# Full layer kernel in raw Bass: layernorm, RoPE attention with an exact row-max pass, one-hot expert FFN, SiLU gate and residual

A Trainium2 kernel in raw Bass, reviewed for correctness before it was run.

## The reference

~~~python
import numpy as np
import jax
import jax.numpy as jnp
def _softmax(x, axis=-1):
    return jax.nn.softmax(x, axis=axis)
def _gelu(x):
    return jax.nn.gelu(x, approximate=True)
def _silu(x):
    return jax.nn.silu(x)
def _sigmoid(x):
    return jax.nn.sigmoid(x)
def _layernorm(x, axis=-1, eps=1e-05):
    m = jnp.mean(x, axis=axis, keepdims=True)
    v = jnp.var(x, axis=axis, keepdims=True)
    return (x - m) / jnp.sqrt(v + eps)
def _scatter_add(tgt, idx, src, axis=0):
    return tgt.at[idx].add(src)
def _segment_sum(src, seg, n):
    return jax.ops.segment_sum(src, seg, n)
kernel_name = 'mk_recurrent_d1_jaxref_r4_ee35cf'
def setup_inputs(seed: int=0):
    np.random.seed(seed)
    _w = jnp.asarray
    def _L0_attn_setup():
        import jax, jax.numpy as jnp
        import numpy as np
        N_HEADS = 16
        ROPE_BASE = 10000.0
        def _rope(x):
            B, L, H, Dh = x.shape
            half = Dh // 2
            inv_freq = 1.0 / ROPE_BASE ** (jnp.arange(0, half, dtype=jnp.float32) / half)
            ang = jnp.arange(L, dtype=jnp.float32)[:, None] * inv_freq[None, :]
            cos = jnp.concatenate([jnp.cos(ang), jnp.cos(ang)], axis=-1).astype(x.dtype)
            sin = jnp.concatenate([jnp.sin(ang), jnp.sin(ang)], axis=-1).astype(x.dtype)
            cos = cos[None, :, None, :]
            sin = sin[None, :, None, :]
            x1, x2 = (x[..., :half], x[..., half:])
            rot = jnp.concatenate([-x2, x1], axis=-1)
            return x * cos + rot * sin
        key = jax.random.key(seed)
        k1, k2, k3 = jax.random.split(key, 3)
        B, L, D = (2, 512, 256)
        x = jax.random.normal(k1, (B, L, D), dtype=jnp.float32)
        w_qkv = jax.random.normal(k2, (3 * D, D), dtype=jnp.float32) * D ** (-0.5)
        w_out = jax.random.normal(k3, (D, D), dtype=jnp.float32) * D ** (-0.5)
        return {'x': x, 'w_qkv': w_qkv, 'w_out': w_out}
    _L0_attn_in = _L0_attn_setup()
    def _L0_ffn_setup():
        import jax, jax.numpy as jnp
        import numpy as np
        B, S, H, E, D = (4, 1024, 256, 8, 64)
        key = jax.random.key(seed)
        k0, k1, k2, k3, k4 = jax.random.split(key, 5)
        scale_h = 1.0 / np.sqrt(H)
        scale_d = 1.0 / np.sqrt(D)
        return {'x': jax.random.normal(k0, (B, S, H), dtype=jnp.float32), 'gate_w': jax.random.normal(k1, (E, H), dtype=jnp.float32) * scale_h, 'wg': jax.random.normal(k2, (E, H, D), dtype=jnp.float32) * scale_h, 'wu': jax.random.normal(k3, (E, H, D), dtype=jnp.float32) * scale_h, 'wd': jax.random.normal(k4, (E, D, H), dtype=jnp.float32) * scale_d}
    _L0_ffn_in = _L0_ffn_setup()
    _d = {'L0_attn_x': _L0_attn_in['x'], 'L0_attn_w_qkv': _L0_attn_in['w_qkv'], 'L0_attn_w_out': _L0_attn_in['w_out'], 'L0_ffn_gate_w': _L0_ffn_in['gate_w'], 'L0_ffn_wg': _L0_ffn_in['wg'], 'L0_ffn_wu': _L0_ffn_in['wu'], 'L0_ffn_wd': _L0_ffn_in['wd']}
    _x0 = _d['L0_attn_x']
    _d['L0_attn_x'] = jax.random.normal(jax.random.fold_in(jax.random.key(seed), 1), (2, 2048, 256), dtype=_x0.dtype)
    del _x0
    return _d
def reference(L0_attn_x, L0_attn_w_qkv, L0_attn_w_out, L0_ffn_gate_w, L0_ffn_wg, L0_ffn_wu, L0_ffn_wd):
    def _L0_attn_ref(x, w_qkv, w_out):
        import jax, jax.numpy as jnp
        import numpy as np
        N_HEADS = 16
        ROPE_BASE = 10000.0
        def _rope(x):
            B, L, H, Dh = x.shape
            half = Dh // 2
            inv_freq = 1.0 / ROPE_BASE ** (jnp.arange(0, half, dtype=jnp.float32) / half)
            ang = jnp.arange(L, dtype=jnp.float32)[:, None] * inv_freq[None, :]
            cos = jnp.concatenate([jnp.cos(ang), jnp.cos(ang)], axis=-1).astype(x.dtype)
            sin = jnp.concatenate([jnp.sin(ang), jnp.sin(ang)], axis=-1).astype(x.dtype)
            cos = cos[None, :, None, :]
            sin = sin[None, :, None, :]
            x1, x2 = (x[..., :half], x[..., half:])
            rot = jnp.concatenate([-x2, x1], axis=-1)
            return x * cos + rot * sin
        B, L, D = x.shape
        H = N_HEADS
        Dh = D // H
        qkv = jnp.einsum('bld,ed->ble', x, w_qkv)
        q, k, v = jnp.split(qkv, 3, axis=-1)
        q = q.reshape(B, L, H, Dh)
        k = k.reshape(B, L, H, Dh)
        v = v.reshape(B, L, H, Dh)
        q = _rope(q)
        k = _rope(k)
        scale = 1.0 / jnp.sqrt(jnp.asarray(Dh, dtype=x.dtype))
        scores = jnp.einsum('blhd,bmhd->bhlm', q, k) * scale
        attn = jax.nn.softmax(scores, axis=-1)
        out = jnp.einsum('bhlm,bmhd->blhd', attn, v).reshape(B, L, D)
        return jnp.einsum('bld,ed->ble', out, w_out)
    def _L0_ffn_ref(x, gate_w, wg, wu, wd):
        import jax, jax.numpy as jnp
        import numpy as np
        B, S, H, E, D = (4, 1024, 256, 8, 64)
        b, s, h = x.shape
        xf = x.reshape(-1, h)
        logits = jnp.einsum('th,eh->te', xf, gate_w)
        expert_idx = jnp.argmax(logits, axis=-1)
        onehot = jax.nn.one_hot(expert_idx, gate_w.shape[0], dtype=x.dtype)
        g = jnp.einsum('th,ehd->etd', xf, wg)
        u = jnp.einsum('th,ehd->etd', xf, wu)
        inter = jnp.square(jax.nn.relu(g)) * u
        inter = inter * onehot.T[:, :, None]
        out = jnp.einsum('etd,edh->th', inter, wd)
        return out.reshape(b, s, h)
    x = L0_attn_x
    xn = _layernorm(x, axis=-1)
    s = _L0_attn_ref(xn, L0_attn_w_qkv, L0_attn_w_out)
    g = _silu(_L0_ffn_ref(xn, L0_ffn_gate_w, L0_ffn_wg, L0_ffn_wu, L0_ffn_wd))
    x = x + s * g
    return x
_drawn_inputs = setup_inputs
def setup_inputs(seed=0):
    import zlib
    import numpy as np
    out = dict(_drawn_inputs(seed))
    spreads = {}
    factors = {}
    for name, (base, spread) in spreads.items():
        noise = np.random.default_rng([zlib.crc32(name.encode()), seed]).standard_normal(out[name].shape)
        drawn = base * np.exp(spread * noise) if base else spread * noise
        out[name] = jnp.asarray(drawn.astype(out[name].dtype))
    for name, factor in factors.items():
        out[name] = (out[name] * factor).astype(out[name].dtype)
    return out
~~~

## The kernel

A first version; none has passed the check yet.

The kernel computes `x + attn(xn) * silu(ffn(xn))` for 4096 tokens in four phases that reuse one SBUF arena. Phase one normalises, projects, rotates and routes, evaluates the experts and spills each rotated q/k value to DRAM as three bf16 parts. A scoring pass then finds each query's exact maximum, and a second pass folds its negative into the score matmul as three extra contraction rows, exponentiates, and accumulates row sum and numerator together. The last phase divides, projects, gates and adds the residual, with all ordering done by explicit semaphores.

~~~python
import concourse.bass as bass
from concourse import mybir
from contextlib import ExitStack
def layer_kernel(nc, x_in, w_in, wout_in, wg_in, wu_in, wd_in, rope_in, ident_in, rank_in, out):
    F32, BF16 = mybir.dt.float32, mybir.dt.bfloat16
    ALU, ACT, AX = mybir.AluOpType, mybir.ActivationFunctionType, mybir.AxisListType
    B, L, D = 2, 2048, 256
    H, DH = 16, 16
    E, DE = 8, 64
    P = 128
    NT = B * L // P
    GT = 4
    NG = NT // GT
    W = GT * P
    KC = D // P
    NX = 4
    EC = E * DE // P
    QK = 2 * D
    VG = D + E
    NPART = 3
    QPARTS = (0, 0, 0, 1, 1, 1, 2)
    KPARTS = (0, 1, 2, 0, 1, 2, 0)
    KR = DH * len(QPARTS)
    KS = KR + NPART
    NM = NPART * 2 * KC
    HM = NM // 2
    NH = B * H
    KB = L // P
    QT = L // W
    SCALE = DH ** -0.5
    EPS = 1e-5
    STORES = QT + 1
    LOADS = 7
    x_v = x_in.rearrange("b (t p) d -> p (b t) d", p=P)
    out_v = out.rearrange("b (t p) d -> p (b t) d", p=P)
    ctx = ExitStack()
    with ctx:
        def sb(name, shape, dt=F32):
            return ctx.enter_context(nc.sbuf_tensor(name, shape, dt))
        def sem(name):
            return ctx.enter_context(nc.semaphore(name))
        parts_d = nc.dram_tensor("parts_d", (NPART, 2, D, B * L), BF16, kind="Internal").ap()
        shift_d = nc.dram_tensor("shift_d", (NPART, NH * L), BF16, kind="Internal").ap()
        onum_d = nc.dram_tensor("onum_d", (B, D, L), F32, kind="Internal").ap()
        orec_d = nc.dram_tensor("orec_d", (B, H, L), F32, kind="Internal").ap()
        x_sb = sb("x_sb", [P, NT, D])
        v_sb = sb("v_sb", [P, NT, D])
        gate = sb("gate", [P, NT, D])
        w_sb = sb("w_sb", [P, KC, QK + VG])
        wg_sb = sb("wg_sb", [P, KC, E * DE])
        wu_sb = sb("wu_sb", [P, KC, E * DE])
        wd_sb = sb("wd_sb", [P, EC, D])
        wo_sb = sb("wo_sb", [P, KC, D])
        rope = sb("rope", [P, NT, 3 * DH // 2])
        ident = sb("ident", [P, P])
        ident_b = sb("ident_b", [P, P], BF16)
        rank = sb("rank", [P, E])
        stats = sb("stats", [P, NT, 6])
        mean = sb("mean", [P, NT])
        rstd = sb("rstd", [P, NT])
        tmp = sb("tmp", [P, 4, NT])
        negm = sb("negm", [P, NH * KB])
        ARENA = 21504
        arena = sb("arena", [P, ARENA])
        at = [0]
        def cut(shape, dt=F32):
            n = 1
            for s in shape:
                n *= s
            words = n * (2 if dt == BF16 else 4) // 4
            flat = arena[:, at[0]:at[0] + words]
            at[0] += words
            assert at[0] <= ARENA
            if dt == BF16:
                flat = flat.bitcast(BF16)
            if len(shape) == 1:
                return flat
            names = "abcd"[:len(shape)]
            return flat.rearrange(f"p ({' '.join(names)}) -> p {' '.join(names)}", **dict(zip(names, shape)))
        xn = [cut([GT, D]) for _ in range(2)]
        xnT = [cut([KC, W]) for _ in range(2)]
        qk_s = [cut([QK]) for _ in range(GT)]
        qk_q = [cut([QK], BF16) for _ in range(GT)]
        ra, rb, rq = cut([QK]), cut([QK]), cut([QK])
        parts = [cut([NPART, QK], BF16) for _ in range(2)]
        pst = cut([NM, W], BF16)
        hid = [cut([W]) for _ in range(2)]
        hid_m = [cut([W]) for _ in range(2)]
        hid_q = [cut([W]) for _ in range(2)]
        inter = cut([EC, W])
        ey = [cut([2, D]) for _ in range(2)]
        choice = cut([GT, E, DE], BF16)
        logit = cut([GT, E])
        hit = cut([GT, E])
        won = cut([GT, E])
        best = cut([GT])
        assert at[0] <= ARENA
        at[0] = 0
        qst = [cut([L], BF16) for _ in range(2)]
        kst = [cut([L], BF16) for _ in range(2)]
        prob = [cut([L]) for _ in range(2)]
        vst = [cut([KB, 32]) for _ in range(2)]
        osb = [cut([W]) for _ in range(2)]
        orc = [cut([W]) for _ in range(2)]
        mpart = cut([NPART, NH * KB], BF16)
        mres = cut([NH * KB])
        mrow = cut([NPART, NH * KB], BF16)
        at[0] = 0
        onum = cut([KC, L])
        orec = cut([KC, L])
        res = [cut([2, D]) for _ in range(2)]
        ps = ctx.enter_context(nc.psum_tensor("ps", [P, 8, 512], F32))
        def bank_b(i):
            return ps[:, i, :].bitcast(BF16)
        x_loaded = [sem(f"x_loaded{i}") for i in range(NX)]
        weights_loaded = sem("weights_loaded")
        stats_done = sem("stats_done")
        dve_step = sem("dve_step")
        var_ready = sem("var_ready")
        std_ready = sem("std_ready")
        xn_ready = sem("xn_ready")
        xt_done = sem("xt_done")
        xt_out = sem("xt_out")
        qkv_done = sem("qkv_done")
        qkv_out = sem("qkv_out")
        rope_done = sem("rope_done")
        pt_done = sem("pt_done")
        pt_out = sem("pt_out")
        parts_stored = sem("parts_stored")
        hit_ready = sem("hit_ready")
        choice_ready = sem("choice_ready")
        g_done = sem("g_done")
        mask_done = sem("mask_done")
        u_done = sem("u_done")
        relu_done = sem("relu_done")
        masked = sem("masked")
        squared = sem("squared")
        inter_ready = sem("inter_ready")
        wd_done = sem("wd_done")
        ey_ready = sem("ey_ready")
        gate_ready = sem("gate_ready")
        consts_ready = sem("consts_ready")
        a_loaded = [sem(f"a_loaded{i}") for i in range(2)]
        a_scored = sem("a_scored")
        a_reduced = [sem(f"a_reduced{i}") for i in range(2)]
        mparts_ready = sem("mparts_ready")
        mt_done = sem("mt_done")
        mrow_ready = sem("mrow_ready")
        shift_stored = sem("shift_stored")
        loaded = [sem(f"loaded{i}") for i in range(2)]
        scored_half = [sem(f"scored_half{i}") for i in range(2)]
        exp_done = [sem(f"exp_done{i}") for i in range(2)]
        pv_done = [sem(f"pv_done{i}") for i in range(2)]
        v_staged = [sem(f"v_staged{i}") for i in range(2)]
        o_out = [sem(f"o_out{i}") for i in range(2)]
        o_stored = [sem(f"o_stored{i}") for i in range(2)]
        end_loaded = sem("end_loaded")
        normed = sem("normed")
        proj_done = sem("proj_done")
        res_ready = [sem(f"res_ready{i}") for i in range(2)]
        res_stored = [sem(f"res_stored{i}") for i in range(2)]
        NW = 8
        NP = NH // 2
        NB2 = KB // 2
        ENDT = KB // 2
        SETUP_STEPS = 8
        block = ctx.enter_context(nc.Block())
        def stack_loads(eng, b, h, s, done, shift_row=None):
            for qk, stack, order in ((0, qst, QPARTS), (1, kst, KPARTS)):
                for i in range(2):
                    dst = stack[s][3 * DH * i:3 * DH * (i + 1), :]
                    if qk == 0:
                        src = parts_d[order[3 * i], qk, bass.ds(h * DH, DH), bass.ds(b * L, L)]
                        src = src.unsqueeze(0).to_broadcast([3, DH, L])
                    else:
                        src = parts_d[:, qk, bass.ds(h * DH, DH), bass.ds(b * L, L)]
                    eng.dma_start(dst, src).then_inc(done, 16)
                src = parts_d[order[6], qk, bass.ds(h * DH, DH), bass.ds(b * L, L)]
                eng.dma_start(stack[s][6 * DH:7 * DH, :], src).then_inc(done, 16)
            if shift_row is not None:
                eng.dma_start(qst[s][KR:KS, :], shift_d[:, bass.ds(shift_row, L)]).then_inc(done, 16)
        @block.sync
        def _(sp):
            n = NT // NX
            for i in range(NX):
                sp.dma_start(x_sb[:, i * n:(i + 1) * n, :], x_v[:, i * n:(i + 1) * n, :]).then_inc(x_loaded[i], 16)
            with sp.Fori(0, NG) as g:
                sp.wait_ge(pt_out, g * (2 * GT) + 2 * GT)
                sp.dma_start(parts_d.rearrange("a k (c p) t -> p (a k c) t", p=P)[:, :, bass.ds(g * W, W)],
                             pst).then_inc(parts_stored, 16)
            sp.wait_ge(parts_stored, 16 * NG)
            sp.wait_ge(gate_ready, 2 * NG)
            sp.wait_ge(consts_ready, 2)
            def a_pair(b, j, s, pi):
                stack_loads(sp, b, j * 2 + s, s, a_loaded[s])
            for s in range(2):
                a_pair(0, 0, s, 0)
            with sp.Fori(1, H // 2) as j:
                for s in range(2):
                    sp.wait_ge(a_scored, (j * 2 + s - 1) * KB)
                    a_pair(0, j, s, j)
            with sp.Fori(0, H // 2) as j:
                for s in range(2):
                    sp.wait_ge(a_scored, (j * 2 + s + H - 1) * KB)
                    a_pair(1, j, s, j)
            sp.wait_ge(mrow_ready, NPART)
            sp.dma_start(shift_d.rearrange("a (c r q) -> r a c q", r=P, q=P),
                         mrow.rearrange("p a (c q) -> p a c q", q=P)).then_inc(shift_stored, 16)
            sp.wait_ge(shift_stored, 16)
            def load(b, j, s, n):
                stack_loads(sp, b, j * 2 + s, s, loaded[s], shift_row=n * L)
            def store(b, j, s, pi):
                sp.wait_ge(o_out[s], pi + 1)
                h = j * 2 + s
                for c in range(QT):
                    sp.dma_start(onum_d[b, bass.ds(h * DH, DH), c * W:(c + 1) * W],
                                 osb[s][32 * c + 1:32 * c + 1 + DH, :]).then_inc(o_stored[s], 16)
                sp.dma_start(orec_d[b, bass.ds(h, 1), :].rearrange("d (c t) -> (d c) t", c=QT),
                             orc[s][0:P:32, :]).then_inc(o_stored[s], 16)
            for s in range(2):
                load(0, 0, s, s)
            with sp.Fori(1, H // 2) as j:
                for s in range(2):
                    sp.wait_ge(scored_half[1], j * (2 * KB) + (s - 1) * KB)
                    load(0, j, s, j * 2 + s)
                    store(0, j - 1, s, j - 1)
            for s in range(2):
                sp.wait_ge(scored_half[1], H * KB + (s - 1) * KB)
                load(1, 0, s, H + s)
                store(0, H // 2 - 1, s, H // 2 - 1)
            with sp.Fori(1, H // 2) as j:
                for s in range(2):
                    sp.wait_ge(scored_half[1], j * (2 * KB) + (H + s - 1) * KB)
                    load(1, j, s, j * 2 + s + H)
                    store(1, j - 1, s, j + (H // 2 - 1))
            for s in range(2):
                store(1, H // 2 - 1, s, NP - 1)
            for s in range(2):
                sp.wait_ge(o_stored[s], 16 * STORES * NP)
            def end_load(b):
                for c in range(KC):
                    sp.dma_start(onum[:, c, :], onum_d[b, c * P:(c + 1) * P, :]).then_inc(end_loaded, 16)
                    src = orec_d[b, c * P // DH:(c + 1) * P // DH, :].unsqueeze(1).to_broadcast([P // DH, DH, L])
                    sp.dma_start(orec[:, c, :], src).then_inc(end_loaded, 16)
            end_load(0)
            sp.wait_ge(proj_done, ENDT)
            end_load(1)
        @block.scalar
        def _(act):
            for dst, src in ((ident, ident_in), (w_sb, w_in), (wg_sb, wg_in), (wu_sb, wu_in), (rope, rope_in),
                             (rank, rank_in), (wd_sb, wd_in), (wo_sb, wout_in)):
                act.dma_start(dst[:], src).then_inc(weights_loaded, 16)
            act.wait_ge(var_ready, 1)
            nc.scalar.activation(tmp[:, 3, :], tmp[:, 2, :], ACT.Sqrt).then_inc(std_ready, 1)
            def xt_copy(n, s):
                for i in range(2):
                    act.wait_ge(xt_done, n * 2 + (i + 1))
                    nc.scalar.copy(xnT[s][:, :, i * 2 * P:(i + 1) * 2 * P],
                                   ps[:, 6 + i, :].rearrange("p (k t) -> p k t", k=KC)).then_inc(xt_out, 1)
            def group(n, s, has_next):
                if True:
                    act.wait_ge(rope_done, n * GT)
                    act.wait_ge(hit_ready, n)
                for j in range(GT):
                    o = 2 * (j % 2)
                    act.wait_ge(qkv_done, n * GT + (j + 1))
                    nc.scalar.copy(qk_s[j], ps[:, o, :])
                    nc.scalar.activation(qk_q[j], ps[:, o, :], ACT.Square)
                    nc.scalar.copy(v_sb[:, bass.ds(n * GT + j, 1), :], ps[:, o + 1, 0:D].unsqueeze(1))
                    nc.scalar.copy(logit[:, j, :], ps[:, o + 1, D:VG]).then_inc(qkv_out, 1)
                if has_next:
                    xt_copy(n + 1, 1 - s)
                for c in range(EC):
                    act.wait_ge(g_done, n * EC + (c + 1))
                    act.wait_ge(masked, n * EC + max(c - 1, 0))
                    nc.scalar.activation(hid[c % 2], ps[:, 2 * (c % 2), :], ACT.Relu).then_inc(relu_done, 1)
                    for i in range(2):
                        if c == 0 and i == 0:
                            act.wait_ge(parts_stored, n * 16)
                        act.wait_ge(pt_done, (n * GT + c) * 2 + i + 1)
                        nc.scalar.copy(pst[:, i * HM:(i + 1) * HM, c * P:(c + 1) * P],
                                       bank_b(5)[:, 0:HM * P].rearrange("p (m t) -> p m t", m=HM)).then_inc(pt_out, 1)
                        if i == 0:
                            act.wait_ge(masked, n * EC + (c + 1))
                            act.wait_ge(inter_ready, n * EC + max(c - 1, 0))
                            nc.scalar.activation(hid_q[c % 2], hid_m[c % 2], ACT.Square).then_inc(squared, 1)
                for i in range(2):
                    act.wait_ge(gate_ready, n * 2)
                    act.wait_ge(wd_done, n * 2 + (i + 1))
                    nc.scalar.activation(ey[i], ps[:, 6 + i, :].rearrange("p (t d) -> p t d", d=D), ACT.Exp,
                                         scale=-1.0).then_inc(ey_ready, 1)
            xt_copy(0, 0)
            with act.Fori(0, NG // 2 - 1) as gp:
                for s in range(2):
                    group(gp * 2 + s, s, True)
            group(NG - 2, 0, True)
            group(NG - 1, 1, False)
            with act.Fori(0, NP) as pi:
                for s in range(2):
                    for kb in range(KB):
                        g = pi * (2 * KB) + (s * KB + kb)
                        act.wait_ge(pv_done[kb % 2], pi * KB + (s * NB2 + kb // 2))
                        for u in range(2):
                            act.wait_ge(scored_half[u], g + 1)
                            nc.scalar.activation(prob[kb % 2][:, 2 * u * W:2 * (u + 1) * W].rearrange(
                                "p (a t) -> p a t", a=2), ps[:, 2 * u:2 * u + 2, :], ACT.Exp,
                                scale=SCALE).then_inc(exp_done[u], 1)
            for b in range(B):
                for i in range(ENDT):
                    n = b * ENDT + i
                    act.wait_ge(res_ready[i % 2], n // 2 + 1)
                    act.dma_start(out_v[:, 2 * n:2 * n + 2, :], res[i % 2]).then_inc(res_stored[i % 2], 16)
            for i in range(2):
                act.wait_ge(res_stored[i], 16 * B * ENDT // 2)
        @block.vector
        def _(dve):
            base, count = [0], [0]
            def link(ins):
                count[0] += 1
                ins.then_inc(dve_step, 1)
                dve.wait_ge(dve_step, base[0] + count[0])
            def memset_ones():
                for s in range(2):
                    nc.vector.memset(vst[s], 1.0)
                    nc.vector.memset(kst[s][96:KS, :], 1.0).then_inc(consts_ready, 1)
            for i in range(NX):
                dve.wait_ge(x_loaded[i], 16)
                with dve.Fori(0, NT // NX) as t:
                    nc.vector.bn_stats(stats[:, bass.ds(t + i * (NT // NX), 1), :],
                                       x_sb[:, bass.ds(t + i * (NT // NX), 1), :]).then_inc(stats_done, 1)
            dve.wait_ge(stats_done, NT)
            link(nc.vector.tensor_tensor(mean[:], stats[:, :, 1], stats[:, :, 4], ALU.add))
            link(nc.vector.tensor_scalar(mean[:], mean[:], 0.5, None, ALU.mult))
            link(nc.vector.tensor_tensor(tmp[:, 0, :], stats[:, :, 1], stats[:, :, 4], ALU.subtract))
            link(nc.vector.tensor_tensor(tmp[:, 0, :], tmp[:, 0, :], tmp[:, 0, :], ALU.mult))
            link(nc.vector.tensor_tensor(tmp[:, 1, :], stats[:, :, 2], stats[:, :, 5], ALU.add))
            link(nc.vector.tensor_scalar(tmp[:, 1, :], tmp[:, 1, :], 1.0 / D, EPS, ALU.mult, ALU.add))
            nc.vector.scalar_tensor_tensor(out=tmp[:, 2, :], in0=tmp[:, 0, :], scalar=0.25, in1=tmp[:, 1, :],
                                           op0=ALU.mult, op1=ALU.add).then_inc(var_ready, 1)
            dve.wait_ge(std_ready, 1)
            link(nc.vector.reciprocal(rstd[:], tmp[:, 3, :]))
            dve.wait_ge(weights_loaded, 16 * NW)
            link(nc.vector.tensor_copy(ident_b[:], ident[:]))
            def norm(n, s, first=False):
                if not first:
                    dve.wait_ge(xt_done, n * 2 - 2)
                for j in range(GT):
                    t = bass.ds(n * GT + j, 1)
                    ins = nc.vector.tensor_scalar(xn[s][:, j, :], x_sb[:, t, :], mean[:, t], rstd[:, t],
                                                  ALU.subtract, ALU.mult)
                ins.then_inc(xn_ready, 1)
            def rotate(n, j):
                t = n * GT + j
                tab = rope[:, bass.ds(t, 1), :]
                hd = DH // 2
                dve.wait_ge(qkv_out, t + 1)
                q2 = qk_s[j].rearrange("p (h d) -> p h d", d=hd)
                q4 = qk_s[j].rearrange("p (h a d) -> p h a d", a=2, d=hd)
                b4 = rb.rearrange("p (h a d) -> p h a d", a=2, d=hd)
                nc.vector.tensor_tensor(ra.rearrange("p (h d) -> p h d", d=hd), q2,
                                        tab[:, :, 0:hd].to_broadcast([P, 2 * QK // DH, hd]), ALU.mult)
                nc.vector.tensor_tensor(b4[:, :, 0, :], q4[:, :, 1, :],
                                        tab[:, :, 2 * hd:3 * hd].to_broadcast([P, QK // DH, hd]), ALU.mult)
                link(nc.vector.tensor_tensor(b4[:, :, 1, :], q4[:, :, 0, :],
                                             tab[:, :, hd:2 * hd].to_broadcast([P, QK // DH, hd]), ALU.mult))
                link(nc.vector.tensor_tensor(rq, ra, rb, ALU.add))
                if j < 2:
                    dve.wait_ge(pt_done, n * (2 * GT))
                else:
                    dve.wait_ge(pt_done, t * 2 - 2)
                part = parts[j % 2]
                link(nc.vector.tensor_copy(part[:, 0, :], rq))
                link(nc.vector.tensor_tensor(ra, rq, part[:, 0, :], ALU.subtract))
                link(nc.vector.tensor_copy(part[:, 1, :], ra))
                nc.vector.tensor_tensor(part[:, 2, :], ra, part[:, 1, :], ALU.subtract).then_inc(rope_done, 1)
            def route(n):
                dve.wait_ge(qkv_out, n * GT + GT)
                full = [P, GT, E]
                link(nc.vector.tensor_reduce(best, logit, AX.X, ALU.max))
                link(nc.vector.tensor_tensor(hit, logit, best.unsqueeze(2).to_broadcast(full), ALU.is_equal))
                link(nc.vector.tensor_tensor(hit, hit, rank[:].unsqueeze(1).to_broadcast(full), ALU.mult))
                link(nc.vector.tensor_reduce(best, hit, AX.X, ALU.max))
                dve.wait_ge(choice_ready, n)
                nc.vector.tensor_tensor(won, hit, best.unsqueeze(2).to_broadcast(full),
                                        ALU.is_equal).then_inc(hit_ready, 1)
            def expert(n, c):
                m = n * EC + c
                dve.wait_ge(relu_done, m + 1)
                dve.wait_ge(mask_done, m + 1)
                dve.wait_ge(squared, n * EC + max(c - 1, 0))
                nc.vector.tensor_tensor(hid_m[c % 2], hid[c % 2], ps[:, 4, :], ALU.mult).then_inc(masked, 1)
                dve.wait_ge(squared, m + 1)
                dve.wait_ge(u_done, m + 1)
                if c == 0:
                    dve.wait_ge(wd_done, n * 2)
                nc.vector.tensor_tensor(inter[:, c, :], hid_q[c % 2], ps[:, 1 + 2 * (c % 2), :],
                                        ALU.mult).then_inc(inter_ready, 1)
            def silu(n):
                for i in range(2):
                    dve.wait_ge(ey_ready, n * 2 + (i + 1))
                    link(nc.vector.tensor_scalar(ey[i], ey[i], 1.0, None, ALU.add))
                    link(nc.vector.reciprocal(ey[i], ey[i]))
                    nc.vector.tensor_tensor(gate[:, bass.ds(n * GT + 2 * i, 2), :],
                                            ps[:, 6 + i, :].rearrange("p (t d) -> p t d", d=D), ey[i],
                                            ALU.mult).then_inc(gate_ready, 1)
            STEPS = 4 * 5 + 4 + 4
            def group(n, s, has_next):
                rotate(n, 0)
                if has_next:
                    norm(n + 1, 1 - s)
                rotate(n, 1)
                route(n)
                expert(n, 0)
                rotate(n, 2)
                expert(n, 1)
                rotate(n, 3)
                expert(n, 2)
                expert(n, 3)
                silu(n)
            assert count[0] == SETUP_STEPS
            norm(0, 0, first=True)
            with dve.Fori(0, NG // 2 - 1) as gp:
                base[0], count[0] = gp * (2 * STEPS) + SETUP_STEPS, 0
                for s in range(2):
                    group(gp * 2 + s, s, True)
                assert count[0] == 2 * STEPS
            base[0], count[0] = SETUP_STEPS + (NG - 2) * STEPS, 0
            group(NG - 2, 0, True)
            group(NG - 1, 1, False)
            dve.wait_ge(parts_stored, 16 * NG)
            memset_ones()
            with dve.Fori(0, NP) as pi:
                for s in range(2):
                    for t in range(KB):
                        m = pi * (2 * KB) + (s * KB + t)
                        dve.wait_ge(a_scored, m + 1)
                        o = 4 * (t % 2)
                        nc.vector.tensor_reduce(negm[:, bass.ds(m, 1)], ps[:, o:o + 4, :], AX.XY, ALU.max,
                                                negate=True).then_inc(a_reduced[t % 2], 1)
            for i in range(2):
                dve.wait_ge(a_reduced[i], NH * NB2)
            link(nc.vector.tensor_copy(mpart[:, 0, :], negm[:]))
            link(nc.vector.tensor_tensor(mres, negm[:], mpart[:, 0, :], ALU.subtract))
            link(nc.vector.tensor_copy(mpart[:, 1, :], mres))
            nc.vector.tensor_tensor(mpart[:, 2, :], mres, mpart[:, 1, :], ALU.subtract).then_inc(mparts_ready, 1)
            for a in range(NPART):
                dve.wait_ge(mt_done, a + 1)
                nc.vector.tensor_copy(mrow[:, a, :], bank_b(a)[:, 0:NH * KB]).then_inc(mrow_ready, 1)
            with dve.Fori(0, NP) as pi:
                for s in range(2):
                    dve.wait_ge(pv_done[1], pi * KB + (s + 1) * NB2)
                    dve.wait_ge(o_stored[s], pi * (16 * STORES))
                    nc.vector.tensor_copy(osb[s], ps[:, 4 + s, :])
                    for c in range(QT):
                        ins = nc.vector.reciprocal(orc[s][32 * c:32 * c + 1, :], ps[32 * c:32 * c + 1, 4 + s, :])
                    ins.then_inc(o_out[s], 1)
            base[0], count[0] = base[0] + count[0], 0
            for b in range(B):
                dve.wait_ge(end_loaded, 16 * 2 * KC * (b + 1))
                for i in range(2 * QT):
                    c, t = i % KC, i // KC
                    sl = onum[:, c, t * W:(t + 1) * W]
                    nc.vector.tensor_tensor(sl, sl, orec[:, c, t * W:(t + 1) * W], ALU.mult).then_inc(normed, 1)
                for i in range(ENDT):
                    n = b * ENDT + i
                    dve.wait_ge(proj_done, n + 1)
                    if n >= 2:
                        dve.wait_ge(res_stored[i % 2], 16 * (n // 2))
                    link(nc.vector.tensor_tensor(res[i % 2], ps[:, i % 4, :].rearrange("p (t d) -> p t d", d=D),
                                                 gate[:, 2 * n:2 * n + 2, :], ALU.mult))
                    nc.vector.tensor_tensor(res[i % 2], res[i % 2], x_sb[:, 2 * n:2 * n + 2, :],
                                            ALU.add).then_inc(res_ready[i % 2], 1)
        @block.gpsimd
        def _(pool):
            with pool.Fori(0, NG) as n:
                pool.wait_ge(hit_ready, n + 1)
                pool.wait_ge(mask_done, n * EC)
                nc.gpsimd.tensor_copy(choice, won.unsqueeze(3).to_broadcast([P, GT, E, DE])).then_inc(choice_ready, 1)
            def stage(b, j, s, pi):
                pool.wait_ge(o_out[s], pi)
                h = j * 2 + s
                nc.gpsimd.tensor_copy(vst[s][:, :, 1:1 + DH],
                                      v_sb[:, b * KB:(b + 1) * KB, bass.ds(h * DH, DH)]).then_inc(v_staged[s], 1)
            pool.wait_ge(consts_ready, 2)
            for b in range(B):
                with pool.Fori(0, H // 2) as j:
                    for s in range(2):
                        stage(b, j, s, j + b * (H // 2))
        @block.tensor
        def _(pe):
            pe.wait_ge(weights_loaded, 16 * NW)
            pe.wait_ge(dve_step, SETUP_STEPS)
            def transpose_x(n, s):
                pe.wait_ge(xn_ready, n + 1)
                for j in range(GT):
                    for k in range(KC):
                        last = nc.tensor.transpose(ps[:, 6 + j // 2, (2 * k + j % 2) * P:(2 * k + j % 2 + 1) * P],
                                                   xn[s][:, j, k * P:(k + 1) * P], ident[:])
                    if j % 2:
                        last.then_inc(xt_done, 1)
            def group(n, s, has_next):
                pe.wait_ge(xt_out, n * 2 + 2)
                for j in range(GT):
                    o = 2 * (j % 2)
                    if j < 2:
                        pe.wait_ge(inter_ready, n * EC)
                    else:
                        pe.wait_ge(qkv_out, n * GT + j - 1)
                    for k in range(KC):
                        xt = xnT[s][:, k, j * P:(j + 1) * P]
                        nc.tensor.matmul(ps[:, o, :], xt, w_sb[:, k, 0:QK], start=(k == 0), stop=(k == KC - 1))
                        last = nc.tensor.matmul(ps[:, o + 1, 0:VG], xt, w_sb[:, k, QK:QK + VG],
                                                start=(k == 0), stop=(k == KC - 1))
                    last.then_inc(qkv_done, 1)
                pe.wait_ge(gate_ready, n * 2)
                if has_next:
                    transpose_x(n + 1, 1 - s)
                for c in range(EC):
                    m = n * EC + c
                    o = 2 * (c % 2)
                    if c < 2:
                        pe.wait_ge(qkv_out, n * GT + (c + 3))
                    else:
                        pe.wait_ge(inter_ready, m - 1)
                    for k in range(KC):
                        last = nc.tensor.matmul(ps[:, o, :], wg_sb[:, k, c * P:(c + 1) * P], xnT[s][:, k, :],
                                                start=(k == 0), stop=(k == KC - 1))
                    last.then_inc(g_done, 1)
                    if c == 0:
                        pe.wait_ge(choice_ready, n + 1)
                    pe.wait_ge(masked, m)
                    for j in range(GT):
                        last = nc.tensor.matmul(ps[:, 4, j * P:(j + 1) * P],
                                                choice[:, j, :, :].rearrange("p e d -> p (e d)")[:, c * P:(c + 1) * P],
                                                ident_b[:], start=True, stop=True)
                    last.then_inc(mask_done, 1)
                    for i in range(2):
                        if i == 0:
                            pe.wait_ge(rope_done, m + 1)
                        else:
                            for k in range(KC):
                                last = nc.tensor.matmul(ps[:, o + 1, :], wu_sb[:, k, c * P:(c + 1) * P],
                                                        xnT[s][:, k, :], start=(k == 0), stop=(k == KC - 1))
                            last.then_inc(u_done, 1)
                        pe.wait_ge(pt_out, m * 2 + i)
                        for q in range(HM):
                            a, kc = divmod(i * HM + q, 2 * KC)
                            last = nc.tensor.transpose(bank_b(5)[:, q * P:(q + 1) * P],
                                                       parts[c % 2][:, a, kc * P:(kc + 1) * P], ident_b[:])
                        last.then_inc(pt_done, 1)
                pe.wait_ge(inter_ready, n * EC + EC)
                if has_next:
                    pe.wait_ge(xt_out, n * 2 + 4)
                for j in range(GT):
                    for c in range(EC):
                        last = nc.tensor.matmul(ps[:, 6 + j // 2, (j % 2) * D:(j % 2 + 1) * D],
                                                inter[:, c, j * P:(j + 1) * P], wd_sb[:, c, :],
                                                start=(c == 0), stop=(c == EC - 1))
                    if j % 2:
                        last.then_inc(wd_done, 1)
            transpose_x(0, 0)
            with pe.Fori(0, NG // 2 - 1) as gp:
                for s in range(2):
                    group(gp * 2 + s, s, True)
            group(NG - 2, 0, True)
            group(NG - 1, 1, False)
            pe.wait_ge(pt_out, 2 * NT)
            pe.wait_ge(gate_ready, 2 * NG)
            with pe.Fori(0, NP) as pi:
                for s in range(2):
                    pe.wait_ge(a_loaded[s], pi * (16 * (LOADS - 1)) + 16 * (LOADS - 1))
                    for t in range(KB):
                        pe.wait_ge(a_reduced[t % 2], pi * KB + (s * NB2 + t // 2))
                        for c in range(QT):
                            last = nc.tensor.matmul(ps[:, 4 * (t % 2) + c, :], qst[s][0:KR, t * P:(t + 1) * P],
                                                    kst[s][0:KR, c * W:(c + 1) * W], start=True, stop=True)
                        last.then_inc(a_scored, 1)
            pe.wait_ge(mparts_ready, 1)
            for a in range(NPART):
                for c in range(NH * KB // P):
                    last = nc.tensor.transpose(bank_b(a)[:, c * P:(c + 1) * P], mpart[:, a, c * P:(c + 1) * P],
                                               ident_b[:])
                last.then_inc(mt_done, 1)
            pe.wait_ge(mrow_ready, NPART)
            def score(s, kb, g):
                for u in range(2):
                    pe.wait_ge(exp_done[u], g)
                    for c in (2 * u, 2 * u + 1):
                        last = nc.tensor.matmul(ps[:, c, :], kst[s][0:KS, kb * P:(kb + 1) * P],
                                                qst[s][0:KS, c * W:(c + 1) * W], start=True, stop=True)
                    last.then_inc(scored_half[u], 1)
            def pair(pi, last_pair):
                for s in range(2):
                    for kb in range(KB):
                        g = pi * (2 * KB) + (s * KB + kb)
                        if kb < KB - 1:
                            score(s, kb + 1, g + 1)
                        elif s == 0:
                            pe.wait_ge(loaded[1], (pi + 1) * (16 * LOADS))
                            score(1, 0, g + 1)
                        elif not last_pair:
                            pe.wait_ge(loaded[0], (pi + 2) * (16 * LOADS))
                            score(0, 0, g + 1)
                        if kb == 0:
                            pe.wait_ge(v_staged[s], pi + 1)
                            pe.wait_ge(o_out[s], pi)
                        for c in range(QT):
                            if c % 2 == 0:
                                pe.wait_ge(exp_done[c // 2], g + 1)
                            last = nc.tensor.matmul(ps[32 * c:32 * (c + 1), 4 + s, :], vst[s][:, kb, :],
                                                    prob[kb % 2][:, c * W:(c + 1) * W],
                                                    start=(kb == 0), stop=(kb == KB - 1))
                        last.then_inc(pv_done[kb % 2], 1)
            pe.wait_ge(loaded[0], 16 * LOADS)
            score(0, 0, 0)
            with pe.Fori(0, NP - 1) as pi:
                pair(pi, False)
            pair(NP - 1, True)
            for b in range(B):
                for i in range(ENDT):
                    n = b * ENDT + i
                    pe.wait_ge(normed, b * 2 * QT + KC * (i // 2 + 1))
                    if n >= 4:
                        pe.wait_ge(res_ready[i % 2], n // 2 - 1)
                    for t in range(2):
                        for k in range(KC):
                            last = nc.tensor.matmul(ps[:, i % 4, t * D:(t + 1) * D],
                                                    onum[:, k, (2 * i + t) * P:(2 * i + t + 1) * P], wo_sb[:, k, :],
                                                    start=(k == 0), stop=(k == KC - 1))
                    last.then_inc(proj_done, 1)
def kernel(L0_attn_x, L0_attn_w_qkv, L0_attn_w_out, L0_ffn_gate_w, L0_ffn_wg, L0_ffn_wu, L0_ffn_wd):
    import numpy as np
    import concourse.bacc as bacc
    from concourse import mybir
    from concourse.bass_utils import run_bass_kernel_spmd
    def rows(a):
        return np.ascontiguousarray(a.reshape(-1, 128, a.shape[-1]).transpose(1, 0, 2))
    x = np.ascontiguousarray(L0_attn_x)
    e, d, f = L0_ffn_wg.shape
    length, half = x.shape[1], 8
    inv = np.float32(1.0) / np.float32(10000.0) ** (np.arange(half, dtype=np.float32) / np.float32(half))
    ang = np.arange(length, dtype=np.float32)[:, None] * inv[None, :].astype(np.float32)
    table = np.concatenate([np.cos(ang), np.sin(ang), -np.sin(ang)], axis=-1).astype(np.float32)
    arrays = {
        "x": x,
        "w": rows(np.concatenate([np.asarray(L0_attn_w_qkv), np.asarray(L0_ffn_gate_w)], axis=0).T),
        "wout": rows(np.asarray(L0_attn_w_out).T),
        "wg": rows(np.asarray(L0_ffn_wg).transpose(1, 0, 2).reshape(d, e * f)),
        "wu": rows(np.asarray(L0_ffn_wu).transpose(1, 0, 2).reshape(d, e * f)),
        "wd": rows(np.asarray(L0_ffn_wd).reshape(e * f, d)),
        "rope": np.tile(rows(table), (1, x.shape[0], 1)),
        "ident": np.eye(128, dtype=np.float32),
        "rank": np.tile(np.arange(e, 0, -1, dtype=np.float32), (128, 1)),
    }
    nc = bacc.Bacc("TRN2", target_bir_lowering=False, num_devices=1)
    args, feed = [], {}
    for name, a in arrays.items():
        feed[f"in_{name}"] = a
        args.append(nc.dram_tensor(f"in_{name}", a.shape, mybir.dt.from_np(a.dtype), kind="ExternalInput").ap())
    args.append(nc.dram_tensor("out", x.shape, mybir.dt.float32, kind="ExternalOutput").ap())
    layer_kernel(nc, *args)
    got = run_bass_kernel_spmd(nc, [feed], core_ids=[0])
    return got.results[0]["out"]
~~~

## The check

The check is the build for the chip, then a run in the instruction-level simulator with its race detector on. The run must end, and the outputs must be finite and agree with the reference within bounds. The ways it can end:

A. it passes
B. a data race: two accesses to the same memory (SBUF, PSUM or DRAM) that nothing orders, a PSUM bank conflict among them
C. a semaphore race: a wait that different increments can meet, or an increment or clear that is not ordered with a wait and can change what the wait sees
D. deadlock or hang: instructions wait on each other for ever, whether the build finds the cycle, the simulator stops, or the run times out
E. NaN or inf turns up in an output or on the way
F. wrong values: finite, but they differ from the reference by more than the check allows
G. a read of memory that was never written or still holds another tile's data, or an access out of bounds
H. the build refuses the kernel: no space, an operand or instruction that the hardware rules do not allow, or a check of the builder such as low-precision accumulation
I. the chip stops the program with an error

## The review, before the run

**Arena handover.** `qst`/`kst` reuse words 0–4096, which held `xn` and `xnT`. SP loads them only after `parts_stored` 128, `gate_ready` 16 and `consts_ready` 2. The `kst` and `vst` memsets follow `dve.wait_ge(parts_stored, 16 * NG)`, and the DVE has by then waited for the last `u_done`. `onum`/`orec` cover `qst`, `kst` and `prob`; SP first waits `o_stored[s]` to 1280 = 16·5·16, which implies every PV matmul finished.

**Space.** Phase one cuts 20580 of 21504 words and phase two 13312. All SBUF tensors sum to 212320 bytes per partition. The Trainium skill's SBUF page leaves about 208 KiB (212992) after the descriptor scratch. It fits, with about 500 bytes spare.

**Phase one PSUM.**
- Banks 0–3 pass from qkv to g/u through `qkv_out` (c+3 for c<2) and `inter_ready` (m-1 after that). The next group waits `inter_ready >= n * EC`.
- Bank 4 is guarded by `masked >= m`, and bank 5 by `pt_out >= m * 2 + i`.
- Banks 6/7 are guarded by `gate_ready` and `xt_out`.
- ACT and DVE never read one bank unordered: `ey_ready` separates the two reads in `silu`.

**Phase one buffers.** `hid`, `hid_m` and `hid_q` use distance-two waits that count correctly. `parts[j % 2]` waits `t * 2 - 2`, which is both halves of tile t-2. `pst` is overwritten only after `parts_stored >= n * 16`. No cycle appears: `rotate(n,2)` needs tile 0's transposes, and those need DVE work, such as `rotate(n,0)` and `route(n)`, that comes before it.

**Same-engine order.** Every DVE read-after-write is linked. The count is 8 setup steps, then 5·4+4+4 = 28 per group, matching `STEPS`. Between `rotate(n,0)` and `rotate(n,1)`, `ra` is overwritten with no wait after its last read. That is a write after a read on one in-order engine, so it should be safe. `gate` is read at the end behind `proj_done`, and PE had waited for `gate_ready`.

**Maximum pass.** Six DMAs per slot make 96, as awaited. A reload waits `a_scored >= (n-1)*KB`, exactly when head n-2 is finished. `a_reduced[t % 2]` advances 8 per head, and `pi * KB + (s * NB2 + t // 2)` matches. After the transposes, `mrow[r, a, c*128+q]` lands at `(c*128+r)*128+q`, equal to `(head*16+t)*128+q`. The DRAM-side a and c strides merge, so that store stays three-dimensional.

**Second pass.** Seven loads make 112. The `scored_half[1]` reload threshold is again (n-1)·16. `prob[kb % 2]` waits all earlier PVs of its parity. `pv_done[1]` at `pi * KB + (s + 1) * NB2` is the head's last block. `osb`/`orc` wait `pi * 80`. SP alternates load and store, and each load is issued before PE needs it.

**Accumulation.** Each PV group owns one 32-partition quadrant of bank 4+s. By the skill's PSUM page, a first matmul clears bits only in the quadrants it writes, so the four interleaved groups do not disturb each other. Score banks are fresh on every block.

**Uninitialised reads.** `kst[96:115]` is set to one before rows 96–111 are loaded, and `vst` is filled with ones. `orc` is read only at partitions 0, 32, 64 and 96. `qk_q` is written and never read, which is harmless.

**Numerics.** The seven bf16 products leave roughly 2^-24 error, and the shift cancels in softmax. `rank` breaks routing ties toward the first index. Variance from the even and odd statistics is correct for equal counts. `exp(-y)` stays finite for these spreads.

**Tail.** `normed`, `proj_done`, `res_ready` (n//2-1) and `res_stored` (16·(n//2)) agree with four PSUM banks and two `res` slots.

**Least trust.** The builder's shape and start-partition rules deserve the least. `stack_loads` gives a `[48, L]` destination a `[3, 16, L]` source. `norm` writes `[P, D]` from `[P, 1, D]`. PV puts fp32 output at partition 96 with no explicit tile position. The skill's TensorE page lists 96 as a legal column tile. The element counts agree and each partition step is in dim 0, so nothing shown forbids these forms.

A 57%, B 9%, C 3%, D 5%, E 2%, F 6%, G 3%, H 14%, I 1%.

Forecast: A

## The result

The version failed with a data race.

~~~text
RaceCondition: Single-core race (core 0)
WRITE(arena) without proper synchronization with prior op READ(arena) which is DVE instruction #53, but this WRITE is only synchronized with DVE instructions through #52.
Prior Instruction I-1515 : DVE TensorTensor wait:S[dve_step]>=R[DVE_tmp_1512] out=[dt.bfloat16@arena_set+18432:[[43008, 128], [1, 512]]] in=[dt.float32@arena_set+7168:[[21504, 128], [1, 512]], dt.bfloat16@arena_set+17920:[[43008, 128], [1, 512]]] op=AluOpType.subtract  update:S[rope_done]++1
Current Instruction I-1586 : DVE TensorTensor out=[dt.float32@arena_set+7168:[[21504, 128], [1, 512]]] in=[dt.float32@arena_set+4608:[[21504, 128], [1, 512]], dt.float32@rope_set:R[DVE_tmp_1591][[768, 128], [0, 64], [1, 8]]] op=AluOpType.mult 
~~~

## The repair

A later version passed the same check. Against the failing version:

~~~diff
--- before.py
+++ after.py
@@ -354,6 +354,7 @@
                 tab = rope[:, bass.ds(t, 1), :]
                 hd = DH // 2
                 dve.wait_ge(qkv_out, t + 1)
+                dve.wait_ge(rope_done, t)
                 q2 = qk_s[j].rearrange("p (h d) -> p h d", d=hd)
                 q4 = qk_s[j].rearrange("p (h a d) -> p h a d", a=2, d=hd)
                 b4 = rb.rearrange("p (h a d) -> p h a d", a=2, d=hd)
@@ -375,6 +376,7 @@
                 nc.vector.tensor_tensor(part[:, 2, :], ra, part[:, 1, :], ALU.subtract).then_inc(rope_done, 1)
             def route(n):
                 dve.wait_ge(qkv_out, n * GT + GT)
+                dve.wait_ge(hit_ready, n)
                 full = [P, GT, E]
                 link(nc.vector.tensor_reduce(best, logit, AX.X, ALU.max))
                 link(nc.vector.tensor_tensor(hit, logit, best.unsqueeze(2).to_broadcast(full), ALU.is_equal))
@@ -475,10 +477,12 @@
             with pool.Fori(0, NG) as n:
                 pool.wait_ge(hit_ready, n + 1)
                 pool.wait_ge(mask_done, n * EC)
-                nc.gpsimd.tensor_copy(choice, won.unsqueeze(3).to_broadcast([P, GT, E, DE])).then_inc(choice_ready, 1)
+                many = won.unsqueeze(3).to_broadcast([P, GT, E, DE])
+                nc.gpsimd.tensor_tensor(choice, many, many, ALU.mult).then_inc(choice_ready, 1)
             def stage(b, j, s, pi):
                 pool.wait_ge(o_out[s], pi)
                 h = j * 2 + s
+                pool.wait_ge(consts_ready, 2)
                 nc.gpsimd.tensor_copy(vst[s][:, :, 1:1 + DH],
                                       v_sb[:, b * KB:(b + 1) * KB, bass.ds(h * DH, DH)]).then_inc(v_staged[s], 1)
             pool.wait_ge(consts_ready, 2)
~~~

## Which parts matter

Each of these was run through the same check:

- only the part of the repair at lines 357 to 357 (from `q2 = qk_s[j].rearrange("p (h d) -> p h d", d=hd)`) of the failing version: passed the check
- only the part of the repair at lines 378 to 378 (from `full = [P, GT, E]`) of the failing version: failed with a data race, as before
- only the part of the repair at lines 478 to 478 (from `nc.gpsimd.tensor_copy(choice, won.unsqueeze(3).to_broadcast([P, GT, E,`) of the failing version: failed with a data race, as before
- only the part of the repair at lines 482 to 482 (from `nc.gpsimd.tensor_copy(vst[s][:, :, 1:1 + DH],`) of the failing version: failed with a data race, as before

## Why

**The fault.** `rotate` ends with an instruction that the DVE itself does not wait for:

`nc.vector.tensor_tensor(part[:, 2, :], ra, part[:, 1, :], ALU.subtract).then_inc(rope_done, 1)`

It reads `ra`. The next call of `rotate` begins by writing `ra`:

`nc.vector.tensor_tensor(ra.rearrange("p (h d) -> p h d", d=hd), q2,`

Every other reader of `ra`, `rb` and `rq` in `rotate` is wrapped in `link`, which waits on `dve_step`. Only the last subtract signals `rope_done` instead, and no wait of the DVE looked at that semaphore.

**The instructions, by address.** The cuts put `qk_s[0]` at word 4096, `qk_s[1]` at 4608, `ra` at 7168 and `parts[0]` at word 8704, which is bf16 element 17408. I-1515 reads 7168 and 17920 and writes 18432, so it is the final subtract for `parts[0]`. I-1586 reads 4608 and writes 7168, so it is the first multiply of `rotate(n, 1)`. The pair is therefore `rotate(n, 0)` followed by `rotate(n, 1)`.

**The trip, by count.** The DVE runs 32 `bn_stats`, six linked steps, the variance step, `reciprocal` and the copy to `ident_b`, which makes 41. `norm(0, 0, first=True)` adds four, up to #45. `rotate(0, 0)` then takes #46 to #53: three multiplies, the add, the copy to `part[:, 0, :]`, the subtract into `ra`, the copy to `part[:, 1, :]` as #52, and the unlinked subtract as #53. The message's "#53" and "through #52" match this, so the report falls on group 0.

**Why nothing else orders the pair.**
- Between the two calls stands `norm(n + 1, 1 - s)`. Its wait is `dve.wait_ge(xt_done, n * 2 - 2)`, which is 0 for group 1.
- `rotate(0, 1)` waits `dve.wait_ge(qkv_out, t + 1)`. That comes from ACT, which had waited only for `rope_done` at `n * GT`, here 0.
- `dve.wait_ge(pt_done, n * (2 * GT))` comes after the write of `ra`.

The same gap recurs in every group by the code. The later pairs have cover: `route` contains links after `rotate(n, 1)`. After `rotate(n, 2)`, `expert(n, 1)` waits for `squared`, which ACT raises only after a `masked` increment of a later DVE instruction. The same holds after `rotate(n, 3)`.

**The repair.** The line that matters is `dve.wait_ge(rope_done, t)` at the head of `rotate`. `rope_done` rises once per tile, in tile order, only from that final subtract. At tile t the value t therefore means that all earlier subtracts have completed, and the first tile waits for 0. It cannot block, because the increments come from earlier DVE instructions whose own needs do not depend on this wait. This adds a real completion wait before `ra` is written again. The run with this line alone passed.

**Lines that have nothing to do with it.** `dve.wait_ge(hit_ready, n)` in `route`, the change of the `choice` copy to a `tensor_tensor`, and the extra `consts_ready` wait in `stage` each failed with a data race as before when applied alone. The check passes without them.

**Not settled.** The message stops at the first pair. Whether the detector would also report the same pair in each later group was not run on its own.

## On a chip

Nothing shown demonstrates harm on a chip. The Trainium skill's VectorE page measures stale data for a same-engine read after a write without a semaphore, but says nothing of a write after a read; the TensorE page calls this engine's queue strict FIFO, and in all but the last group four `norm` instructions stand between the two. Wrong values are therefore unlikely, an inference from those pages and the code that was not run on hardware.

## The review in hindsight

The review found the exact pair and talked itself out of it: "`ra` is overwritten with no wait after its last read. That is a write after a read on one in-order engine, so it should be safe." It took issue order on one engine as enough and did not ask whether the race detector counts it as ordering. It then put the race at 9% and named builder shape rules as the place of least trust.

The check named a race detector, so the question was whether a completion wait covers the pair. The kernel answers that. It links its dependent DVE steps with completion waits, but the final subtract in `rotate` reads a shared scratch buffer and its signal, `rope_done`, is one the DVE never awaits. The review's "Every DVE read-after-write is linked" covered one direction of dependency only. Tracing the waits before the next `ra` write (`xt_done`, `qkv_out`) back to ACT's `act.wait_ge(rope_done, n * GT)` gives at most n·4, one short of the n·4 + 1 needed. The same trace would have shown why the other three hand-overs of `ra` are covered.

## What to carry to other kernels

In a kernel with hand-written semaphores, check scratch buffers for a write after a read on the same engine as well as for a read after a write: this race detector did not accept the DVE's issue order as ordering. Look first at the last instruction of a helper that is called repeatedly, since its signal often goes to another engine and nothing brings it back. For each reuse, trace the waits, and any explicit drain, before the overwrite and compute whether the value they imply includes the last reader; one short was a race to this detector here.
